# A change to a kernel

A Trainium2 kernel in Tile for eight cores. Each change is traced through the code before it is run; then its result is given, and at the end why.

## The inputs

From the reference program:

~~~python
kernel_name = 'mk_adj_preln_d2_adj_r2_c40eba'
_drawn_inputs = setup_float32
def setup_float32(seed: int=0):
    np.random.seed(seed)
    _w = jnp.asarray
    def _rec_inputs():
        import jax
        import jax.numpy as jnp
        _gk = jax.random.key(0)
        x = -0.0002037 + 1 * jax.random.normal(jax.random.fold_in(_gk, 1), (5000, 128), jnp.float32)
        _a = jax.random.bernoulli(jax.random.fold_in(_gk, 2), 0.0032, (5000, 5000))
        _af = _a.astype(jnp.float32)
        adj = _af
        return (x, adj)
    x, adj = _rec_inputs()
    def _L0_gnn_setup():
        import jax, jax.numpy as jnp
        import numpy as np
        N = 5000
        F = 128
        C = 16
        AL = 0.1
        EPS = 1e-12
        key = jax.random.key(0)
        k1, k2, k3, k4 = jax.random.split(key, 4)
        A = (jax.random.uniform(k1, (N, N)) > 0.99).astype(jnp.float32)
        x = jax.random.normal(k2, (N, F), dtype=jnp.float32)
        h0 = jax.random.normal(k3, (N, F), dtype=jnp.float32)
        labels = jax.random.randint(k4, (N,), 0, C)
        y = jax.nn.one_hot(labels, C, dtype=jnp.float32)
        return {'input': x, 'A': A, 'h0': h0, 'y': y}
    _L0_gnn_all = _L0_gnn_setup()
    _L0_gnn_in = {k: v for k, v in _L0_gnn_all.items() if k in ('h0', 'y')}
    del _L0_gnn_all
    def _L1_gnn_setup():
        import jax, jax.numpy as jnp
        import numpy as np
        N = 4096
        D = 128
        ALPHA = 0.2
        NEG_INF = -9000000000000000.0
        key = jax.random.key(0)
        k1, k2, k3, k4, k5, k6 = jax.random.split(key, 6)
        inputs = jax.random.normal(k1, (N, D), dtype=jnp.float32)
        adj = (jax.random.uniform(k2, (N, N)) < 32.0 / N).astype(jnp.float32)
        adj = jnp.maximum(adj, jnp.eye(N, dtype=jnp.float32))
        cmt_weight = jax.random.uniform(k3, (N, 1), dtype=jnp.float32)
        W = jax.random.normal(k4, (D, D), dtype=jnp.float32) * (1.0 / np.sqrt(D))
        a1 = jax.random.normal(k5, (D, 1), dtype=jnp.float32) * 0.1
        a2 = jax.random.normal(k6, (D, 1), dtype=jnp.float32) * 0.1
        return {'inputs': inputs, 'adj': adj, 'cmt_weight': cmt_weight, 'W': W, 'a1': a1, 'a2': a2}
    _L1_gnn_all = _L1_gnn_setup()
    _L1_gnn_in = {k: v for k, v in _L1_gnn_all.items() if k in ('cmt_weight', 'W', 'a1', 'a2')}
    del _L1_gnn_all
    return {'x': x, 'adj': adj, 'L0_gnn_h0': _L0_gnn_in['h0'], 'L0_gnn_y': _L0_gnn_in['y'], 'L1_gnn_cmt_weight': _L1_gnn_in['cmt_weight'], 'L1_gnn_W': _L1_gnn_in['W'], 'L1_gnn_a1': _L1_gnn_in['a1'], 'L1_gnn_a2': _L1_gnn_in['a2']}
def setup_float32(seed=0):
    import zlib
    import numpy as np
    out = dict(_drawn_inputs(seed))
    spreads = {}
    factors = {'L1_gnn_a1': 3.676}
    for name, (base, spread) in spreads.items():
        noise = np.random.default_rng([zlib.crc32(name.encode()), seed]).standard_normal(out[name].shape)
        drawn = base * np.exp(spread * noise) if base else spread * noise
        out[name] = jnp.asarray(drawn.astype(out[name].dtype))
    for name, factor in factors.items():
        out[name] = (out[name] * factor).astype(out[name].dtype)
    return out
def setup_inputs():
    return {k: jnp.asarray(v).astype(jnp.bfloat16) for k, v in setup_float32(0).items()}
~~~

## The kernel

This version passes the check below.

~~~python
import concourse.bass as bass
from concourse import mybir
from concourse.masks import make_identity
AF = mybir.ActivationFunctionType
ALU = mybir.AluOpType
BF = mybir.dt.bfloat16
F32 = mybir.dt.float32
U16 = mybir.dt.uint16
ET = mybir.EngineType
N, D, C = 5000, 128, 16
NT, NB, P = 40, 5, 128
NR = 8
TAIL = N - P
DUP = NT * P - N
PW = 136
HW_ = PW // 2
F0 = 40.0
EPS = 1e-5
TINY = 1e-30
E1 = 3
def input_shard_spec():
    return {}
def kernel(tc, ins, outs):
    nc = tc.nc
    V, S, G, T = nc.vector, nc.scalar, nc.gpsimd, nc.tensor
    x, adj, h0, y = ins["x"], ins["adj"], ins["L0_gnn_h0"], ins["L0_gnn_y"]
    W, a1, a2 = ins["L1_gnn_W"], ins["L1_gnn_a1"], ins["L1_gnn_a2"]
    out = outs[0]
    pid = nc.partition_id()
    base4 = nc.s_assert_within(pid * 640 + 4 * P - (pid // 7) * DUP, 0, TAIL,
                               skip_runtime_bounds_check_because="4480 + 512 - 120 is the largest value, at pid 7")
    def row0(b):
        return pid * 640 + b * P if b < 4 else base4
    with (
        tc.sbuf_pool(name="cst", bufs=1) as cst,
        tc.sbuf_pool(name="big", bufs=1) as big,
        tc.sbuf_pool(name="rot", bufs=2) as rot,
        tc.sbuf_pool(name="sml", bufs=2) as sml,
        tc.tile_pool(name="drm", bufs=1, space=bass.MemoryType.DRAM) as drm,
        tc.psum_pool(name="pst", bufs=2) as pst,
    ):
        xs = big.tile([P, NT, D], BF, name="xs")
        at = big.tile([P, NB, NT, P], BF, name="at")
        h = big.tile([P, NT, D], BF, name="h")
        attn = cst.tile([P, NB, P], BF, name="attn")
        yt = cst.tile([P, NT, 32], BF, name="yt")
        wn = cst.tile([P, D], BF, name="wn")
        av = cst.tile([P, 2], BF, name="av")
        h0s = cst.tile([P, NB, D], BF, name="h0s")
        V.memset(yt[:], 0.0)
        S.preload_act_table_set("natural_log_exp_and_others")
        XG = ((0, 10), (10, 25), (25, NT))
        for lo, hi in XG:
            hi = min(hi, NT - 1)
            nc.sync.dma_start(out=xs[:, lo:hi, :], in_=x[lo * P:hi * P, :].rearrange("(t p) f -> p t f", p=P))
        nc.scalar.dma_start(out=yt[:, 0:NT - 1, 0:C], in_=y[0:(NT - 1) * P, :].rearrange("(t p) c -> p t c", p=P))
        nc.scalar.dma_start(out=yt[:, NT - 1, 0:C], in_=y[TAIL:N, :])
        nc.scalar.dma_start(out=xs[:, NT - 1, :], in_=x[TAIL:N, :])
        G.dma_start(out=wn[:], in_=W[:, :])
        G.dma_start(out=av[:, 0:1], in_=a2[:, :])
        G.dma_start(out=av[:, 1:2], in_=a1[:, :])
        for b in range(NB):
            cuts = (0, NT - 1) if b < NB - 1 else (0, 32, NT - 1)
            for lo, hi in zip(cuts, cuts[1:]):
                nc.sync.dma_start_transpose(out=at[:, b, lo:hi, :], in_=adj[bass.ds(row0(b), P), lo * P:hi * P])
            if b == 0:
                nc.sync.dma_start(out=attn[:, 0:4, :], in_=adj[bass.ds(row0(0), 4 * P), TAIL:N].rearrange("(b p) f -> p b f", p=P))
                nc.sync.dma_start(out=attn[:, 4, :], in_=adj[bass.ds(row0(4), P), TAIL:N])
                nc.sync.dma_start(out=h0s[:, 0:4, :], in_=h0[bass.ds(row0(0), 4 * P), :].rearrange("(b p) f -> p b f", p=P))
                nc.sync.dma_start(out=h0s[:, 4, :], in_=h0[bass.ds(row0(4), P), :])
        ident = cst.tile([P, P], BF, name="ident")
        make_identity(nc, ident[:])
        idtiny = cst.tile([P, P], BF, name="idtiny")
        V.tensor_scalar(out=idtiny[:], in0=ident[:], scalar1=TINY, scalar2=None, op0=ALU.mult)
        onesb = cst.tile([P, P], BF, name="onesb")
        V.memset(onesb[:], 1.0)
        epst = cst.tile([P, 1], F32, name="epst")
        V.memset(epst[:], EPS)
        val = cst.tile([P, NT], BF, name="val")
        V.memset(val[:], 1.0)
        V.memset(val[0:DUP, NT - 1:NT], 0.0)
        vown = cst.tile([P, NB], F32, name="vown")
        V.tensor_copy(out=vown[:], in_=val[:, bass.ds(pid * NB, NB)])
        y4 = cst.tile([P, 10, P], BF, name="y4")
        own4 = cst.tile([P, NB, P], BF, name="own4")
        wcat = cst.tile([P, D + 2], BF, name="wcat")
        xh = cst.tile([P, NB, D], F32, name="xh")
        x1 = cst.tile([P, NB, D], F32, name="x1")
        x1p = cst.tile([P, NB, D], F32, name="x1p")
        x1d = drm.tile([NB * P, D], F32, name="x1d")
        payf = [cst.tile([P, n, HW_], F32, name=f"payf{k}") for k, n in enumerate((E1, NB - E1))]
        every = [big.tile([P, NR, n, HW_], F32, name=f"every{k}") for k, n in enumerate((E1, NB - E1))]
        for t in payf:
            V.memset(t[:], 0.0)
        rrow = cst.tile([P, NB, P], BF, name="rrow")
        fin = [cst.tile([P, n, D], BF, name=f"fin{k}") for k, n in enumerate((3, 2))]
        gath = [big.tile([P, NR, n, D], BF, name=f"gath{k}") for k, n in enumerate((3, 2))]
        with tc.psum_pool(name="psA", bufs=1) as psA, tc.psum_pool(name="psS", bufs=1) as psS:
            yown = cst.tile([P, NB, 4, 32], BF, name="yown")
            V.tensor_copy(out=yown[:], in_=yt[:, bass.ds(pid * NB, NB), None, :].to_broadcast([P, NB, 4, 32]))
            for q0, q1 in ((0, 8), (8, 10)):
                tp = pst.tile([P, 8, P], BF, name="tp")
                for q in range(q0, q1):
                    T.transpose(tp[:, q - q0, :], yt[:, 4 * q:4 * q + 4, :].rearrange("p a c -> p (a c)"), ident[:])
                V.tensor_copy(out=y4[:, q0:q1, :], in_=tp[:, 0:q1 - q0, :])
            tp = pst.tile([P, 8, P], BF, name="tp")
            for b in range(NB):
                T.transpose(tp[:, b, :], yown[:, b, :, :].rearrange("p a c -> p (a c)"), ident[:])
            V.tensor_copy(out=own4[:], in_=tp[:, 0:NB, :])
            tp = pst.tile([P, 8, P], BF, name="tp")
            T.transpose(tp[:, 0, :], wn[:], ident[:])
            wt = cst.tile([P, P], BF, name="wt")
            V.tensor_copy(out=wt[:], in_=tp[:, 0, :])
            tpf = pst.tile([P, 2], F32, name="tp")
            T.matmul(tpf[:], lhsT=wt[:], rhs=av[:], start=True, stop=True)
            V.tensor_copy(out=wcat[:, 0:D], in_=wn[:])
            V.tensor_copy(out=wcat[:, D:D + 2], in_=tpf[:])
            tp = pst.tile([P, 8, P], BF, name="tp")
            for b in range(NB):
                T.transpose(tp[:, b, :], attn[:, b, :], ident[:])
            V.tensor_copy(out=at[:, :, NT - 1, :], in_=tp[:, 0:NB, :])
            def ln_stats(lo, n):
                st = sml.tile([P, 15, 6], F32, name="st")
                for t in range(n):
                    V.bn_stats(out=st[:, t, :], in_=xs[:, lo + t, :])
                mv = sml.tile([P, 15, 4], F32, name="mv")
                s, d, m2, _ = (mv[:, 0:n, k] for k in range(4))
                V.tensor_tensor(out=d, in0=st[:, 0:n, 1], in1=st[:, 0:n, 4], op=ALU.subtract)
                V.tensor_tensor(out=m2, in0=st[:, 0:n, 2], in1=st[:, 0:n, 5], op=ALU.add)
                V.tensor_tensor(out=s, in0=st[:, 0:n, 1], in1=st[:, 0:n, 4], op=ALU.add)
                V.tensor_tensor(out=d, in0=d, in1=d, op=ALU.mult)
                V.scalar_tensor_tensor(out=m2, in0=d, scalar=32.0, in1=m2, op0=ALU.mult, op1=ALU.add)
                rs = sml.tile([P, 15], F32, name="rs")
                S.activation(out=rs[:, 0:n], in_=m2, func=AF.Ln, scale=1.0 / D, bias=epst[:])
                S.activation(out=rs[:, 0:n], in_=rs[:, 0:n], func=AF.Exp, scale=-0.5)
                nmr = sml.tile([P, 15], F32, name="nmr")
                V.scalar_tensor_tensor(out=nmr[:, 0:n], in0=s, scalar=-0.5, in1=rs[:, 0:n], op0=ALU.mult, op1=ALU.mult)
                return rs, nmr
            def ln_apply(lo, n, rs, nmr):
                kp, kv = n * 3 // 5, n * 4 // 5
                for t in range(n):
                    if t < kv:
                        (G if t < kp else V).tensor_scalar(
                            out=h[:, lo + t, :], in0=xs[:, lo + t, :], scalar1=rs[:, t:t + 1],
                            scalar2=nmr[:, t:t + 1], op0=ALU.mult, op1=ALU.add)
                    else:
                        S.activation(out=h[:, lo + t, :], in_=xs[:, lo + t, :], func=AF.Relu,
                                     scale=rs[:, t:t + 1], bias=nmr[:, t:t + 1])
            def ln_relu(lo, n):
                kv = n * 4 // 5
                V.tensor_scalar(out=h[:, lo:lo + kv, :], in0=h[:, lo:lo + kv, :], scalar1=0.0, scalar2=None, op0=ALU.max)
            THIRDS = ((0, 4, 11), (4, 8, 27), (8, 10, 36))
            tiles = {}
            def scores(b, t):
                q0, q1, _ = THIRDS[t]
                ss = rot.tile([P, 16, P], BF, name="ss", bufs=5)
                ab = rot.tile([P, 16, P], BF, name="ab", bufs=4)
                tiles[b, t] = ss, ab
                sp = [psS.tile([P, 4, P], F32, name=f"sp{g}") for g in range(4)]
                for q in range(q0, q1):
                    for g in range(4):
                        T.matmul(sp[g][:, q - q0, :], lhsT=y4[32 * g:32 * g + 32, q, :],
                                 rhs=own4[32 * g:32 * g + 32, b, :], start=True, stop=True,
                                 tile_position=(32 * g, 0))
                for g in range(4):
                    S.activation(out=ss[:, g:4 * (q1 - q0):4, :], in_=sp[g][:, 0:q1 - q0, :], func=AF.Copy)
            def mult(b, t):
                q0, q1, p0 = THIRDS[t]
                ss, ab = tiles[b, t]
                n, k = 4 * (q1 - q0), p0 - 4 * q0
                G.tensor_tensor(out=ss[:, k:n, :], in0=ss[:, k:n, :], in1=at[:, b, p0:4 * q1, :], op=ALU.mult)
                V.tensor_tensor(out=ss[:, 0:k, :], in0=ss[:, 0:k, :], in1=at[:, b, 4 * q0:p0, :], op=ALU.mult)
            def absol(b, t, part):
                q0, q1, p0 = THIRDS[t]
                ss, ab = tiles[b, t]
                n, k = 4 * (q1 - q0), p0 - 4 * q0
                lo, hi = ((0, k), (k, n))[part]
                V.tensor_scalar(out=ab[:, lo:hi, :].bitcast(U16), in0=ss[:, lo:hi, :].bitcast(U16),
                                scalar1=0x7FFF, scalar2=None, op0=ALU.bitwise_and)
            def prod(b, t):
                q0, q1, _ = THIRDS[t]
                ss, ab = tiles[b, t]
                if t == 0:
                    tiles[b] = psA.tile([P, D], F32, name="acc"), psA.tile([P, 1], F32, name="rsum")
                for j in range(4 * q0, 4 * q1):
                    T.matmul(tiles[b][0][:], lhsT=ss[:, j - 4 * q0, :], rhs=h[:, j, :], start=(j == 0), stop=(j == NT - 1))
            def rowsum(b, t):
                q0, q1, _ = THIRDS[t]
                ss, ab = tiles[b, t]
                for j in range(4 * q0, 4 * q1):
                    T.matmul(tiles[b][1][:], lhsT=ab[:, j - 4 * q0, :], rhs=val[:, j:j + 1], start=(j == 0), stop=(j == NT - 1))
            def chain(b):
                acc, rsum = tiles[b]
                ri = sml.tile([P, 1], F32, name="ri")
                st = sml.tile([P, 6], F32, name="st2")
                mv = sml.tile([P, 2], F32, name="mv2")
                rs = sml.tile([P, 1], F32, name="rs2")
                nmr = sml.tile([P, 1], F32, name="nmr2")
                h2 = sml.tile([P, D], BF, name="h2")
                h2t = sml.tile([P, P], BF, name="h2t")
                f1 = sml.tile([P, 1], F32, name="f1")
                dg = sml.tile([P, P], BF, name="dg")
                pk, bb = (0, b) if b < E1 else (1, b - E1)
                pay = payf[pk][:].bitcast(BF)
                pf = payf[pk][:, bb, D // 2 + 1:D // 2 + 4]
                held = {}
                def s0():
                    V.tensor_scalar(out=ri[:], in0=rsum[:], scalar1=1e-12, scalar2=1.0 / 0.9, op0=ALU.max, op1=ALU.mult)
                def s1():
                    V.reciprocal(out=ri[:], in_=ri[:])
                def s2():
                    V.scalar_tensor_tensor(out=x1[:, b, :], in0=acc[:], scalar=ri[:], in1=xh[:, b, :],
                                           op0=ALU.mult, op1=ALU.add)
                    nc.sync.dma_start(out=x1d[b * P:(b + 1) * P, :], in_=x1[:, b, :])
                def s3():
                    V.bn_stats(out=st[:], in_=x1[:, b, :])
                def s4():
                    V.bn_aggr(out=mv[:], in_=st[:])
                    S.activation(out=rs[:], in_=mv[:, 1:2], func=AF.Ln, bias=epst[:])
                    S.activation(out=rs[:], in_=rs[:], func=AF.Exp, scale=-0.5)
                def s5():
                    V.scalar_tensor_tensor(out=nmr[:], in0=mv[:, 0:1], scalar=-1.0, in1=rs[:], op0=ALU.mult, op1=ALU.mult)
                    S.activation(out=h2[:], in_=x1[:, b, :], func=AF.Relu, scale=rs[:], bias=nmr[:])
                def s6():
                    tp = pst.tile([P, P], BF, name="tp")
                    T.transpose(tp[:], h2[:], ident[:])
                    V.tensor_copy(out=h2t[:], in_=tp[:])
                def s7():
                    wp = held["wp"] = pst.tile([P, D + 2], F32, name="tp")
                    T.matmul(wp[:], lhsT=h2t[:], rhs=wcat[:], start=True, stop=True)
                    V.tensor_scalar(out=f1[:], in0=wp[:, D + 1:D + 2], scalar1=F0, scalar2=-F0, op0=ALU.min, op1=ALU.max)
                    S.activation(out=f1[:], in_=f1[:], func=AF.Exp, scale=0.8)
                    S.activation(out=pf[:, 1:2], in_=wp[:, D:D + 1], func=AF.Exp)
                    S.activation(out=pf[:, 2:3], in_=wp[:, D:D + 1], func=AF.Exp, scale=0.2)
                    V.tensor_scalar(out=pay[:, bb, 0:D], in0=wp[:, 0:D], scalar1=vown[:, b:b + 1], scalar2=None, op0=ALU.mult)
                    V.tensor_copy(out=pf[:, 0:1], in_=wp[:, D:D + 1])
                    G.tensor_copy(out=pay[:, bb, D:D + 1], in_=vown[:, b:b + 1])
                def s8():
                    V.tensor_scalar(out=dg[:], in0=ident[:], scalar1=f1[:], scalar2=None, op0=ALU.mult)
                def s9():
                    rp = pst.tile([P, P], F32, name="tp")
                    T.matmul(rp[:], lhsT=onesb[:], rhs=dg[:], start=True, stop=True)
                    S.activation(out=rrow[:, b, :], in_=rp[:], func=AF.Copy)
                return [s0, s1, s2, s3, s4, s5, s6, s7, s8, s9]
            pending = []
            def step(n=1):
                for _ in range(n):
                    if pending:
                        pending.pop(0)()
            with tc.manual_schedule(engines={ET.PE, ET.Activation, ET.DVE, ET.Pool}):
                for k, (lo, hi) in enumerate(XG):
                    n = hi - lo
                    rs, nmr = ln_stats(lo, n)
                    scores(0, k)
                    ln_apply(lo, n, rs, nmr)
                    if k:
                        ln_relu(XG[k - 1][0], XG[k - 1][1] - XG[k - 1][0])
                ln_relu(XG[2][0], XG[2][1] - XG[2][0])
                V.memset(h[0:DUP, NT - 1, :], 0.0)
                V.scalar_tensor_tensor(out=xh[:], in0=h0s[:], scalar=0.1, in1=xs[:, bass.ds(pid * NB, NB), :],
                                       op0=ALU.mult, op1=ALU.add)
                order = [(b, t) for b in range(NB) for t in range(3)]
                for i in range(len(order) + 2):
                    if 3 <= i < len(order):
                        scores(*order[i])
                    if i < len(order):
                        mult(*order[i])
                        step()
                        absol(*order[i], 0)
                        step()
                    if 1 <= i < len(order) + 1:
                        absol(*order[i - 1], 1)
                        step()
                    if i >= 2:
                        prod(*order[i - 2])
                        rowsum(*order[i - 2])
                        if order[i - 2][1] == 2:
                            step(len(pending))
                            pending = chain(order[i - 2][0])
                step(len(pending))
            nc.sync.dma_start(out=x1p[:], in_=x1d[:].rearrange("(p b) f -> p b f", b=NB))
        with (
            tc.psum_pool(name="ps2", bufs=1, reuse_waits="tile") as ps2,
            tc.collective(replica_groups=[list(range(8))],
                          shared_outs=[t[:] for t in every + gath], sems=4) as cc,
        ):
            for k in range(2):
                cc.remote_dma_broadcast_einops(every[k][:], payf[k][:], remote_sem=cc.sems[k], repeat="R p b f -> S p R b f")
            for k in range(2):
                cc.wait_inc(cc.sems[k], 16, acquire=[every[k][:]])
            for b in range(NB):
                V.tensor_scalar(out=at[:, b, :, :], in0=at[:, b, :, :], scalar1=0.0, scalar2=None, op0=ALU.is_gt)
            accs = ps2.tile([P, NB, 512], F32, name="accs")
            uu = ps2.tile([P, D + 1], F32, name="uu")
            seen = 0
            atr = at[:].rearrange("p b (r c) i -> p b r c i", r=NR)
            for k, n in enumerate((E1, NB - E1)):
                ev = every[k][:].bitcast(BF)
                sc = every[k][:, :, :, D // 2 + 2:D // 2 + 4]
                for r in range(NR):
                    xw = rot.tile([P, 3, NB * P], BF, name="xw")
                    ww = rot.tile([P, 3, NB * P], BF, name="ww")
                    xv, wv = (t[:].rearrange("p t (b i) -> p b t i", b=NB) for t in (xw, ww))
                    for t in range(n):
                        V.tensor_scalar(out=xw[:, t, :], in0=rrow[:].rearrange("p b i -> p (b i)"), scalar1=sc[:, r, t, 0:1],
                                        scalar2=sc[:, r, t, 1:2], op0=ALU.mult, op1=ALU.max)
                    np_ = 1 if (k == 0 or r % 2 == 1) else 0
                    cb = k * E1
                    V.tensor_tensor(out=wv[:, :, 0:n - np_, :], in0=xv[:, :, 0:n - np_, :],
                                    in1=atr[:, :, r, cb:cb + n - np_, :], op=ALU.mult)
                    if np_:
                        G.tensor_tensor(out=wv[:, :, n - 1, :], in0=xv[:, :, n - 1, :], in1=atr[:, :, r, cb + n - 1, :], op=ALU.mult)
                    for t in range(n):
                        last = seen == NT - 1
                        T.matmul(uu[:], lhsT=onesb[:], rhs=ev[:, r, t, 0:D + 1], start=(seen == 0), stop=last)
                        for b in range(NB):
                            T.matmul(accs[:, b, 0:D + 1], lhsT=ww[:, t, b::NB], rhs=ev[:, r, t, 0:D + 1],
                                     start=(seen == 0), stop=False)
                        seen += 1
            us = cst.tile([P, D + 1], BF, name="us")
            V.tensor_copy(out=us[:], in_=uu[:])
            rd = cst.tile([P, NB], F32, name="rd")
            for b in range(NB):
                T.matmul(accs[:, b, 0:D + 1], lhsT=idtiny[:], rhs=us[:], start=False, stop=True)
            for k, (b0, b1) in enumerate(((0, 3), (3, 5))):
                V.reciprocal(out=rd[:, b0:b1], in_=accs[:, b0:b1, D])
                nu = sml.tile([P, 3, D], F32, name="nu")
                for b in range(b0, b1):
                    S.activation(out=nu[:, b - b0, :], in_=accs[:, b, 0:D], func=AF.Relu, scale=rd[:, b:b + 1])
                V.tensor_tensor(out=fin[k][:], in0=nu[:, 0:b1 - b0, :], in1=x1p[:, b0:b1, :], op=ALU.add)
                cc.remote_dma_broadcast_einops(gath[k][:], fin[k][:], remote_sem=cc.sems[2 + k], repeat="R p b f -> S p R b f")
            for k, (b0, b1) in enumerate(((0, 3), (3, 5))):
                cc.wait_inc(cc.sems[2 + k], 16, acquire=[gath[k][:]])
                nb = b1 - b0
                eng = (nc.sync, nc.scalar)[k]
                eng.dma_start(out=out[0:7 * 640, :].rearrange("(r p b) f -> p r b f", r=7, b=NB)[:, :, b0:b1, :],
                              in_=gath[k][:, 0:7, :, :])
                eng.dma_start(out=out[4480:4990, :].rearrange("(p b) f -> p b f", b=NB)[:, b0:b1, :],
                              in_=gath[k][0:102, 7, :, :])
                if k == 0:
                    eng.dma_start(out=out[4990:4992, :][None], in_=gath[k][102:103, 7, 0:2, :])
                    eng.dma_start(out=out[4992:4993, :][None], in_=gath[k][126:127, 7, 2:3, :])
                else:
                    eng.dma_start(out=out[4993:4995, :][None], in_=gath[k][126:127, 7, 0:2, :])
                eng.dma_start(out=out[4995:5000, :][None][:, b0:b1, :], in_=gath[k][127:128, 7, :, :])
~~~

## The check

Each version is built for the chip and then run in the instruction-level simulator with its race detector on. The run must end, and the outputs must be finite and agree with the reference within bounds. A version can fail by a data race, a semaphore race, a deadlock, NaN or inf, wrong values, a read of memory that it has not written, or a refusal by the build. The simulator fills memory that was never written with NaN and refuses most reads of bytes that still belong to an earlier tile. Tile gives a tile its slot at its first write; tiles of one tag take their slots in the order in which the code first writes them, while other ready work may be reordered; a deadlock over slots is found when the kernel is built.

## Change 1, to the kernel above

~~~diff
--- before.py
+++ after.py
@@ -17,7 +17,7 @@
 F0 = 40.0
 EPS = 1e-5
 TINY = 1e-30
-E1 = 3
+E1 = 2
 def input_shard_spec():
     return {}
 def kernel(tc, ins, outs):
@@ -37,7 +37,7 @@
         tc.sbuf_pool(name="rot", bufs=2) as rot,
         tc.sbuf_pool(name="sml", bufs=2) as sml,
         tc.tile_pool(name="drm", bufs=1, space=bass.MemoryType.DRAM) as drm,
-        tc.psum_pool(name="pst", bufs=2) as pst,
+        tc.psum_pool(name="pst", bufs=1) as pst,
     ):
         xs = big.tile([P, NT, D], BF, name="xs")
         at = big.tile([P, NB, NT, P], BF, name="at")
@@ -151,7 +151,8 @@
                 V.tensor_scalar(out=h[:, lo:lo + kv, :], in0=h[:, lo:lo + kv, :], scalar1=0.0, scalar2=None, op0=ALU.max)
             THIRDS = ((0, 4, 11), (4, 8, 27), (8, 10, 36))
             tiles = {}
-            def scores(b, t):
+            rsums = psA.tile([P, 8], F32, name="rsums")
+            def scores(b, t, mid=lambda: None):
                 q0, q1, _ = THIRDS[t]
                 ss = rot.tile([P, 16, P], BF, name="ss", bufs=5)
                 ab = rot.tile([P, 16, P], BF, name="ab", bufs=4)
@@ -164,6 +165,8 @@
                                  tile_position=(32 * g, 0))
                 for g in range(4):
                     S.activation(out=ss[:, g:4 * (q1 - q0):4, :], in_=sp[g][:, 0:q1 - q0, :], func=AF.Copy)
+                    if g == 1:
+                        mid()
             def mult(b, t):
                 q0, q1, p0 = THIRDS[t]
                 ss, ab = tiles[b, t]
@@ -181,14 +184,14 @@
                 q0, q1, _ = THIRDS[t]
                 ss, ab = tiles[b, t]
                 if t == 0:
-                    tiles[b] = psA.tile([P, D], F32, name="acc"), psA.tile([P, 1], F32, name="rsum")
+                    tiles[b] = psA.tile([P, D], F32, name="acc", bufs=2), rsums[:, b:b + 1]
                 for j in range(4 * q0, 4 * q1):
                     T.matmul(tiles[b][0][:], lhsT=ss[:, j - 4 * q0, :], rhs=h[:, j, :], start=(j == 0), stop=(j == NT - 1))
             def rowsum(b, t):
                 q0, q1, _ = THIRDS[t]
                 ss, ab = tiles[b, t]
                 for j in range(4 * q0, 4 * q1):
-                    T.matmul(tiles[b][1][:], lhsT=ab[:, j - 4 * q0, :], rhs=val[:, j:j + 1], start=(j == 0), stop=(j == NT - 1))
+                    T.matmul(tiles[b][1], lhsT=ab[:, j - 4 * q0, :], rhs=val[:, j:j + 1], start=(j == 0), stop=(j == NT - 1))
             def chain(b):
                 acc, rsum = tiles[b]
                 ri = sml.tile([P, 1], F32, name="ri")
@@ -205,7 +208,7 @@
                 pf = payf[pk][:, bb, D // 2 + 1:D // 2 + 4]
                 held = {}
                 def s0():
-                    V.tensor_scalar(out=ri[:], in0=rsum[:], scalar1=1e-12, scalar2=1.0 / 0.9, op0=ALU.max, op1=ALU.mult)
+                    V.tensor_scalar(out=ri[:], in0=rsum, scalar1=1e-12, scalar2=1.0 / 0.9, op0=ALU.max, op1=ALU.mult)
                 def s1():
                     V.reciprocal(out=ri[:], in_=ri[:])
                 def s2():
@@ -216,37 +219,51 @@
                     V.bn_stats(out=st[:], in_=x1[:, b, :])
                 def s4():
                     V.bn_aggr(out=mv[:], in_=st[:])
+                def s4a():
                     S.activation(out=rs[:], in_=mv[:, 1:2], func=AF.Ln, bias=epst[:])
                     S.activation(out=rs[:], in_=rs[:], func=AF.Exp, scale=-0.5)
                 def s5():
                     V.scalar_tensor_tensor(out=nmr[:], in0=mv[:, 0:1], scalar=-1.0, in1=rs[:], op0=ALU.mult, op1=ALU.mult)
+                def s5a():
                     S.activation(out=h2[:], in_=x1[:, b, :], func=AF.Relu, scale=rs[:], bias=nmr[:])
                 def s6():
-                    tp = pst.tile([P, P], BF, name="tp")
+                    tp = held["tp"] = pst.tile([P, P], BF, name="tp")
                     T.transpose(tp[:], h2[:], ident[:])
-                    V.tensor_copy(out=h2t[:], in_=tp[:])
+                def s6a():
+                    V.tensor_copy(out=h2t[:], in_=held["tp"][:])
                 def s7():
                     wp = held["wp"] = pst.tile([P, D + 2], F32, name="tp")
                     T.matmul(wp[:], lhsT=h2t[:], rhs=wcat[:], start=True, stop=True)
+                def s7a():
+                    wp = held["wp"]
                     V.tensor_scalar(out=f1[:], in0=wp[:, D + 1:D + 2], scalar1=F0, scalar2=-F0, op0=ALU.min, op1=ALU.max)
-                    S.activation(out=f1[:], in_=f1[:], func=AF.Exp, scale=0.8)
-                    S.activation(out=pf[:, 1:2], in_=wp[:, D:D + 1], func=AF.Exp)
-                    S.activation(out=pf[:, 2:3], in_=wp[:, D:D + 1], func=AF.Exp, scale=0.2)
                     V.tensor_scalar(out=pay[:, bb, 0:D], in0=wp[:, 0:D], scalar1=vown[:, b:b + 1], scalar2=None, op0=ALU.mult)
                     V.tensor_copy(out=pf[:, 0:1], in_=wp[:, D:D + 1])
                     G.tensor_copy(out=pay[:, bb, D:D + 1], in_=vown[:, b:b + 1])
+                def s7b():
+                    S.activation(out=f1[:], in_=f1[:], func=AF.Exp, scale=0.8)
+                    S.activation(out=pf[:, 1:2], in_=pf[:, 0:1], func=AF.Exp)
+                    S.activation(out=pf[:, 2:3], in_=pf[:, 0:1], func=AF.Exp, scale=0.2)
                 def s8():
                     V.tensor_scalar(out=dg[:], in0=ident[:], scalar1=f1[:], scalar2=None, op0=ALU.mult)
                 def s9():
-                    rp = pst.tile([P, P], F32, name="tp")
-                    T.matmul(rp[:], lhsT=onesb[:], rhs=dg[:], start=True, stop=True)
-                    S.activation(out=rrow[:, b, :], in_=rp[:], func=AF.Copy)
-                return [s0, s1, s2, s3, s4, s5, s6, s7, s8, s9]
-            pending = []
-            def step(n=1):
-                for _ in range(n):
-                    if pending:
-                        pending.pop(0)()
+                    held["rp"] = pst.tile([P, P], F32, name="tp")
+                    T.matmul(held["rp"][:], lhsT=onesb[:], rhs=dg[:], start=True, stop=True)
+                def s9a():
+                    S.activation(out=rrow[:, b, :], in_=held["rp"][:], func=AF.Copy)
+                return {(1, "a"): s0, (1, "b"): s1, (1, "c"): s2, (2, "v"): s3, (2, "a"): s4, (3, "m"): s4a,
+                        (3, "v"): s5, (3, "e"): s5a, (4, "p"): s6, (4, "v"): s6a, (4, "q"): s7,
+                        (5, "v"): s7a, (5, "m"): s7b, (5, "a"): s8, (5, "q"): s9, (6, "m"): s9a}
+            live = []
+            def slot(i, name):
+                for i0, c in live:
+                    if (i - i0, name) in c:
+                        c[i - i0, name]()
+            halves = [(b, k) for b in range(NB) for k in range(2)]
+            def mask():
+                b, k = halves.pop(0)
+                lo, hi = 20 * k, 20 * k + 20
+                V.tensor_scalar(out=at[:, b, lo:hi, :], in0=at[:, b, lo:hi, :], scalar1=0.0, scalar2=None, op0=ALU.is_gt)
             with tc.manual_schedule(engines={ET.PE, ET.Activation, ET.DVE, ET.Pool}):
                 for k, (lo, hi) in enumerate(XG):
                     n = hi - lo
@@ -260,24 +277,34 @@
                 V.scalar_tensor_tensor(out=xh[:], in0=h0s[:], scalar=0.1, in1=xs[:, bass.ds(pid * NB, NB), :],
                                        op0=ALU.mult, op1=ALU.add)
                 order = [(b, t) for b in range(NB) for t in range(3)]
-                for i in range(len(order) + 2):
-                    if 3 <= i < len(order):
-                        scores(*order[i])
-                    if i < len(order):
+                last = len(order)
+                for i in range(last + 8):
+                    if 3 <= i < last:
+                        scores(*order[i], mid=lambda: slot(i, "m"))
+                    else:
+                        slot(i, "m")
+                    slot(i, "p")
+                    slot(i, "v")
+                    slot(i, "e")
+                    if i < last:
                         mult(*order[i])
-                        step()
+                    slot(i, "a")
+                    if i < last:
                         absol(*order[i], 0)
-                        step()
-                    if 1 <= i < len(order) + 1:
+                    slot(i, "b")
+                    if 1 <= i < last + 1:
                         absol(*order[i - 1], 1)
-                        step()
-                    if i >= 2:
+                    slot(i, "c")
+                    if 2 <= i < last + 2:
                         prod(*order[i - 2])
                         rowsum(*order[i - 2])
                         if order[i - 2][1] == 2:
-                            step(len(pending))
-                            pending = chain(order[i - 2][0])
-                step(len(pending))
+                            live.append((i, chain(order[i - 2][0])))
+                    slot(i, "q")
+                    if i >= last:
+                        mask()
+                while halves:
+                    mask()
             nc.sync.dma_start(out=x1p[:], in_=x1d[:].rearrange("(p b) f -> p b f", b=NB))
         with (
             tc.psum_pool(name="ps2", bufs=1, reuse_waits="tile") as ps2,
@@ -288,8 +315,6 @@
                 cc.remote_dma_broadcast_einops(every[k][:], payf[k][:], remote_sem=cc.sems[k], repeat="R p b f -> S p R b f")
             for k in range(2):
                 cc.wait_inc(cc.sems[k], 16, acquire=[every[k][:]])
-            for b in range(NB):
-                V.tensor_scalar(out=at[:, b, :, :], in0=at[:, b, :, :], scalar1=0.0, scalar2=None, op0=ALU.is_gt)
             accs = ps2.tile([P, NB, 512], F32, name="accs")
             uu = ps2.tile([P, D + 1], F32, name="uu")
             seen = 0
@@ -298,8 +323,8 @@
                 ev = every[k][:].bitcast(BF)
                 sc = every[k][:, :, :, D // 2 + 2:D // 2 + 4]
                 for r in range(NR):
-                    xw = rot.tile([P, 3, NB * P], BF, name="xw")
-                    ww = rot.tile([P, 3, NB * P], BF, name="ww")
+                    xw = rot.tile([P, NB - E1, NB * P], BF, name="xw")
+                    ww = rot.tile([P, NB - E1, NB * P], BF, name="ww")
                     xv, wv = (t[:].rearrange("p t (b i) -> p b t i", b=NB) for t in (xw, ww))
                     for t in range(n):
                         V.tensor_scalar(out=xw[:, t, :], in0=rrow[:].rearrange("p b i -> p (b i)"), scalar1=sc[:, r, t, 0:1],
~~~

### Trace

1. Hunks in order.
 - `E1 = 2`: `payf`/`every` become 2 and 3 blocks instead of 3 and 2.
 - `pst` goes to `bufs=1`: tag `tp` has one PSUM slot.
 - New `rsums` tile `[P, 8]` F32 in `psA`. `scores` gets `mid`, called after the copy of group 1.
 - `acc` gets `bufs=2`; `rsum` becomes `rsums[:, b:b + 1]`. `rowsum` and `s0` use it as an AP.
 - `chain` is split into more steps, with `held` carrying PSUM tiles, and returns a dict keyed by (offset, slot name).
 - `live`, `slot`, `halves` and `mask` are new. `pending`/`step` go.
 - The main loop runs `last + 8` trips with slots m, p, v, e, a, b, c, q.
 - The `is_gt` pass over `at` moves from the collective region into `mask`.
 - `xw`/`ww` take `NB - E1` in the middle dimension.

2. PSUM space. `pst` holds 1 bank (largest `tp` is `[P, 8, P]` BF, 2048 B). `psA` holds `rsums` 1 + `acc` 2 = 3. `psS` holds `sp0..sp3` = 4. The sum is 8 of 8 banks. Later, `ps2` holds `accs` 5 + `uu` 1 = 6, beside `pst` 1. It fits.

3. `E1 = 2`. For k=0, n=2; `np_` is 1, so DVE multiplies t=0 and Pool t=1, at columns 0 and 1. For k=1, n=3 and `cb = 2`, columns 2..4. The `seen` count is 8·2 + 8·3 = 40 = NT. In `chain`, `pk, bb` gives b=0,1 to block 0 and b=2,3,4 to block 1 at bb 0..2. `xw` has 3 rows as before, and `wv[:, :, 0:n - np_, :]` stays within them. Consistent.

4. `rsums` in one bank: can `start=True` of block b+1 spoil block b? The Trainium skill's PSUM page says the first matmul's flag clears the bits of the whole bank over its quadrants, not the data. Groups do not interleave: `rowsum(b,0..2)` ends with `stop` at j=39 before `rowsum(b+1,0)`. Block b is read by `s0` in slot (1,"a"), and for b=0, i0=4, so that is i=5, ahead of `prod(1,0)`/`rowsum(1,0)` in the same trip. The column is complete and read before the next clear, and same-tile accesses of DVE and PE are ordered by generated semaphores. Sound.

5. `acc` at `bufs=2`: block 0 is read by `s2` in (1,"c"), i=5, also ahead of `prod(1,0)`. Block 2 takes block 0's slot at i=11, long after. No cycle.

6. One `tp` slot: does a chain write a second tile before the first is read? Within one chain: `s6` (4,p), read `s6a` (4,v); `s7` (4,q), read `s7a` (5,v); `s9` (5,q), read `s9a` (6,m). Chains start every 3 trips, so offsets 4, 5, 6 of one meet 1, 2, 3 of the next, where no `tp` is used. The setup transposes each have their `V.tensor_copy` before the next tile's first write. This closes as long as each read follows its write in the trip order.

7. That trip order deserves a run by hand. In a trip with 3 ≤ i < 15, `scores(*order[i], mid=lambda: slot(i, "m"))` comes first, so "m" runs before `slot(i, "p")`, "v", "e", then "a", "b", "c", "q". In later trips `slot(i, "m")` is likewise first.
 - (2,a) `s4` writes `mv`; (3,m) `s4a` reads it: next trip, right.
 - (3,m) `s4a` writes `rs`; (3,v) `s5` reads it, writes `nmr`; (3,e) `s5a`: right.
 - (5,q) `s9`; (6,m) `s9a`: right.
 - (5,v) `s7a` and (5,m) `s7b`: "m" of offset 5 precedes "v" of offset 5.

8. Does `s7b` depend on `s7a`? `s7b` is `S.activation(out=f1[:], in_=f1[:], func=AF.Exp, scale=0.8)`, plus two Exps of `pf[:, 0:1]`. The only earlier writer of `f1` is `V.tensor_scalar(out=f1[:], in0=wp[...])` in `s7a`; the writer of `pf[:, 0:1]` with the scores is also in `s7a`. For chain 0, i0=4, offset 5 is i=9: `scores(3,0)` calls `slot(9,"m")` and emits `s7b`; only afterwards does `slot(9,"v")` emit `s7a`.

9. Could anything else have filled `f1`? It is `sml.tile([P, 1], F32, name="f1")`, made fresh in `chain(b)`, and `sml` has two slots. For chain 0 the first instruction naming it is the Exp that reads it. Those bytes were never written under this tile. For chain 2, reusing chain 0's slot, they would be an earlier tile's bytes. Program order also fixes the dependencies: the later `s7a` becomes a write after that read, so no semaphore can restore the intended order. The manual schedule keeps emission order.

10. Consequences if execution went on. `pf[:, 0:1]` is 0.0 from `V.memset(t[:], 0.0)`, so columns 1 and 2 would become exp(0)=1 in every block. `s7a` then overwrites `f1` with the clamped score without Exp, and `s8`/`s9` build `rrow` from it. The attention weights would therefore be wrong as well, with NaN from the first Exp overwritten in `f1`.

11. `mask`: trips i=15..22 make 8 calls, then `while halves` makes the last 2, which covers 5·2 halves. The last `mult` is at i=14, so every product with the raw `at` precedes masking in program order. Chain 4 has i0=16 and ends at 16+6=22, the final trip. Complete. `sml` tiles: chain b+2 starts work at i0+7, after chain b's offset 6, so two slots suffice.

12. Weighing: PSUM budget, shared `rsums`, single `tp` slot and masking hold. The inverted pair (5,"m")/(5,"v") is certain on every schedule. It is first met at chain 0 as a read of the unwritten `f1`, ahead of any comparison of values. NaN on the way, or wrong values, would be the next forms of the same fault. The forecast is a failure by reading memory that was never written.

Verdict before the run: it reads memory that it has not written, or goes out of bounds (chance of passing: 3 in 100).

### Result

The version read memory that it had not written, or went out of bounds.

~~~text
concourse.bass_interp.WorkerFailure: Worker process crashed during simulation: 1 (exit code 1), 2 (exit code 1), 3 (exit code 1), 4 (exit code 1), 5 (exit code 1), 6 (exit code 1), 7 (exit code 1), 8 (exit code 1)
Worker 1 raised RuntimeError: Attempt to read data for sbuf tensor f1_578 (id: 66) accessed memory that's uninitialized
(The other workers' errors are in this exception's `raised`, and on stderr.)
~~~

## Trying a fix

Steps 8 and 9 found this fault. `f1_578` is the `f1` tile of `chain`, read uninitialized by the first Exp of `s7b` at (5, "m"), before `s7a` at (5, "v"). The repair needs a slot after "v" and before `s8` at "a": "e".

~~~diff
--- before.py
+++ after.py
@@ -254,5 +254,5 @@
                 return {(1, "a"): s0, (1, "b"): s1, (1, "c"): s2, (2, "v"): s3, (2, "a"): s4, (3, "m"): s4a,
                         (3, "v"): s5, (3, "e"): s5a, (4, "p"): s6, (4, "v"): s6a, (4, "q"): s7,
-                        (5, "v"): s7a, (5, "m"): s7b, (5, "a"): s8, (5, "q"): s9, (6, "m"): s9a}
+                        (5, "v"): s7a, (5, "e"): s7b, (5, "a"): s8, (5, "q"): s9, (6, "m"): s9a}
             live = []
             def slot(i, name):
~~~

Every trip calls "v", "e", "a" in that order, so `s7a` fills `f1` and `pf[:, 0:1]`, `s7b` applies Exp, and `s8` reads the result. No key repeats. The single `tp` slot is unaffected, since `s7b` reads SBUF only, and PSUM stays at eight banks. The remaining risk is a fault that the early stop hid in the shared `rsums` bank or in the two-and-three block split; both trace clean. Chance of passing: 92 in 100.

The patched version passed the check.

The pass confirms that `f1` and `pf[:, 0:1]` are filled before `s7b` reads them, and no second fault showed; the patched version was not run on a chip. The patch cures the fault by emission order alone. It gives up the placement of three Exps: in trips with scores they no longer stand between the copies of groups 1 and 2 but follow all four. The other pairs in the dict need no mending.

## Why change 1 failed

The deciding rule is Tile's: it derives dependencies from the order in which the code emits the accesses. With the Exp emitted first, `s7a` becomes merely a later write, and no semaphore makes the Exp wait for it. Before the change one `s7` emitted the clamp ahead of the Exp.

The result on a chip would be wrong too (not run): `rrow` would be built from the clamped score without Exp, and `pf[:, 1:2]` and `pf[:, 2:3]` would be exponentials of zeros.

The trace in hindsight. The forecast was right. Steps 7 to 9 decided it, and they hold.

Step 5 is false in "Block 2 takes block 0's slot at i=11": `prod(2,0)` serves order index 6, so it is emitted at i=8. The conclusion there holds, since `s2` of chain 0 runs at i=5.

The PSUM sum of step 2, the shared `rsums` bank of step 4, the single `tp` slot of step 6 and the ten `mask` halves of step 11 recount correctly, and the patched version keeps them. Step 10's wrong values are consequences of the same inversion, absent from the patched version.

To carry over. When a pipeline stage is split into named slots, list the order in which one trip emits the slots and check that each consumer comes after its producer, by a larger offset or, at the same offset, by a later slot in that order; here "m" ran before "v".
